# A change to a kernel

A Trainium2 kernel in raw Bass. Each change is traced through the code before it is run; then its result is given, and at the end why.

## The inputs

From the reference program:

~~~python
kernel_name = 'mk_decoder_postln_d4_seqx_r4_3a42c5'
~~~

The reference program's inputs, by name, type and shape:

~~~text
x: float32 [2, 1024, 256]
ctx_768: float32 [2, 154, 192]
mask_BxS2_bk0: bool [2, 154]
L0_attn_keys: float32 [4, 512, 256]
L0_attn_values: float32 [4, 512, 256]
L0_attn_attn_mask: bool [4, 512]
L0_attn_mu_r: float32 [256]
L0_attn_mu_k: float32 [256]
L0_attn_mu_v: float32 [256]
L0_attn_mu_g: float32 [256]
L0_attn_mu_a: float32 [256]
L0_attn_mu_d: float32 [256]
L0_attn_dA: float32 [256, 64]
L0_attn_dB: float32 [64, 256]
L0_attn_db: float32 [256]
L0_attn_aA: float32 [256, 64]
L0_attn_aB: float32 [64, 256]
L0_attn_ab: float32 [256]
L0_attn_gA: float32 [256, 64]
L0_attn_gB: float32 [64, 256]
L0_attn_rW1: float32 [256, 307]
L0_attn_rb1: float32 [307]
L0_attn_rW2: float32 [307, 256]
L0_attn_rb2: float32 [256]
L0_attn_kW1: float32 [256, 307]
L0_attn_kb1: float32 [307]
L0_attn_kW2: float32 [307, 256]
L0_attn_kb2: float32 [256]
L0_attn_vW1: float32 [256, 307]
L0_attn_vb1: float32 [307]
L0_attn_vW2: float32 [307, 256]
L0_attn_vb2: float32 [256]
L0_attn_oW1: float32 [256, 307]
L0_attn_ob1: float32 [307]
L0_attn_oW2: float32 [307, 256]
L0_attn_ob2: float32 [256]
L0_attn_rem_mult: float32 [256]
L0_attn_iclr_mix: float32 [256]
L0_attn_bonus_mult: float32 [256]
L0_attn_ln_g: float32 [256]
L0_attn_ln_b: float32 [256]
L0_xattn_wq: float32 [256, 256]
L0_xattn_bq: float32 [256]
L0_xattn_wk: float32 [192, 256]
L0_xattn_bk: float32 [256]
L0_xattn_wv: float32 [192, 256]
L0_xattn_bv: float32 [256]
L0_xattn_wo: float32 [256, 256]
L0_xattn_bo: float32 [256]
L0_ffn_rms_weight: float32 [256]
L0_ffn_gate_w: float32 [8, 256]
L0_ffn_w1: float32 [8, 896, 256]
L0_ffn_w2: float32 [8, 256, 896]
L0_ffn_w3: float32 [8, 896, 256]
L1_attn_Wq: float32 [256, 256]
L1_attn_Wkv: float32 [256, 512]
L1_attn_q_g: float32 [16]
L1_attn_q_b: float32 [16]
L1_attn_k_g: float32 [16]
L1_attn_k_b: float32 [16]
L1_attn_Wwin: float32 [256, 32]
L1_attn_bwin: float32 [32]
L1_attn_Wout: float32 [256, 256]
L1_xattn_Wq: float32 [256, 256]
L1_xattn_bq: float32 [256]
L1_xattn_Wk: float32 [192, 256]
L1_xattn_bk: float32 [256]
L1_xattn_Wv: float32 [192, 256]
L1_xattn_bv: float32 [256]
L1_xattn_Wo: float32 [256, 256]
L1_xattn_bo: float32 [256]
L1_ffn_w1: float32 [1024, 256]
L1_ffn_b1: float32 [1024]
L1_ffn_w2: float32 [256, 1024]
L1_ffn_b2: float32 [256]
L2_attn_q_w: float32 [256, 256]
L2_attn_kv_w: float32 [32, 256]
L2_attn_proj_w: float32 [256, 256]
L2_attn_proj_b: float32 [256]
L2_xattn_Wq: float32 [256, 256]
L2_xattn_bq: float32 [256]
L2_xattn_Wk: float32 [192, 256]
L2_xattn_bk: float32 [256]
L2_xattn_Wv: float32 [192, 256]
L2_xattn_bv: float32 [256]
L2_ffn_rW1: float32 [256, 1024]
L2_ffn_rb1: float32 [1024]
L2_ffn_rW2: float32 [1024, 1024]
L2_ffn_rb2: float32 [1024]
L2_ffn_rW3: float32 [1024, 8]
L2_ffn_rb3: float32 [8]
L2_ffn_eW1: float32 [8, 256, 1024]
L2_ffn_eb1: float32 [8, 1024]
L2_ffn_eW2: float32 [8, 1024, 256]
L2_ffn_eb2: float32 [8, 256]
L3_attn_Wq: float32 [256, 256]
L3_attn_Wkv: float32 [128, 256]
L3_attn_Wproj: float32 [256, 256]
L3_xattn_ln_x_g: float32 [192]
L3_xattn_ln_x_b: float32 [192]
L3_xattn_ln_l_g: float32 [256]
L3_xattn_ln_l_b: float32 [256]
L3_xattn_qn_g: float32 [64]
L3_xattn_kn_g: float32 [64]
L3_xattn_Wq: float32 [256, 256]
L3_xattn_Wkv: float32 [512, 192]
L3_xattn_Wlkv: float32 [512, 256]
L3_xattn_Wo: float32 [256, 256]
L3_xattn_bo: float32 [256]
L3_ffn_W1: float32 [1024, 256]
L3_ffn_b1: float32 [1024]
L3_ffn_W2: float32 [256, 1024]
L3_ffn_b2: float32 [256]
~~~

## The kernel

This version passes the check below. Parts that the changes do not touch are left out, as marked.

~~~python
from contextlib import ExitStack, contextmanager
import numpy as np
import concourse.bass as bass
from concourse import mybir
F32 = mybir.dt.float32
BF16 = mybir.dt.bfloat16
I32 = mybir.dt.int32
U32 = mybir.dt.uint32
ALU = mybir.AluOpType
ACT = mybir.ActivationFunctionType
AX = mybir.AxisListType
P = 128
B, T, C = 2, 1024, 256
N = B * T
# ... lines 15 to 48 left out
            def sem(n):
                s = nc.alloc_semaphore(f"{name}_{n}")
                sems.append(s)
                return s
# ... lines 53 to 56 left out
class Signal:
    def __init__(self, sem, credit=CREDIT):
        self.sem, self.credit = sem, credit
    def start(self, e):
        e.sem_inc(self.sem, self.credit)
    def wait(self, e, n):
        e.wait_ge(self.sem, n + self.credit)
# ... lines 64 to 88 left out
        mean_ready, centred, squared_a, squared_v, summed, rooted, set_up, step, spread_out, applied = (sem(n) for n in (
            "mean_ready", "centred", "squared_a", "squared_v", "summed", "rooted", "set_up", "step", "spread_out", "applied"))
# ... lines 91 to 171 left out
    src = k.zT if src is None else src
    dst = k.xT if dst is None else dst
    units = [[(src[:, c, ts(t, TC)], dst[:, c, ts(t, TC)], c) for c in range(CH)] for t in range(NTC)]
    normalise(k, name, units, C, eps=eps, square_scale=1.0 / C, centre=centre, gain=gain, bias=bias)
def project(k, name, src, weights, ksizes, msizes, finish, engine, tokens=N, per_chunk=1, chunk=TC, loads=()):
# ... lines 177 to 219 left out
def attention(k, name, queries, kT, nkeys, values, store, heads, dim, bound=None, mask=None, pack=None, stage_values=None,
# ... lines 221 to 255 left out
    with k.sublayer(name) as (sb, sem):
# ... lines 257 to 266 left out
        names = ("q_staged", "s_ready", "s_ok", "s_max", "p_ready", "rest_ready", "t_ready", "taken_v", "taken_a", "pv_ready",
                 "inv_ready", "i_ready", "invT_ready", "r_ready", "scale_ready", "stored", "v_staged")
        (q_staged, s_ready, s_ok, s_max, p_ready, rest_ready, t_ready, taken_v, taken_a, pv_ready,
         inv_ready, i_ready, invT_ready, r_ready, scale_ready, stored, v_staged) = (Signal(sem(n)) for n in names)
# ... lines 271 to 284 left out
        def pipelined(e, lead, step):
            lead(0, 0)
            with e.Fori(0, ntiles // 2 - 1) as i:
                for u in range(2):
                    step(i * 2 + u, u, False)
            step(ntiles - 2, 0, False)
            step(ntiles - 1, 1, True)
        with nc.Block() as block:
# ... lines 293 to 300 left out
            def _(pool):
# ... lines 302 to 322 left out
                def step(t, u, last):
                    if not last:
# ... lines 325 to 331 left out
                pipelined(pool, stage_queries, step)
            @block.tensor
            def _(pe):
# ... lines 335 to 370 left out
                def multiply_banks(t, u, s):
                    hs, banks = sets[s]
                    last = first_bank[s + 1] - 1
# ... lines 374 to 382 left out
                    def make(slots):
                        if len(slots) < len(flat):
                            wait_taken(pe, t, first_bank[s] + slots[0] // 4)
                        else:
                            for n in range(first_bank[s], last + 1):
                                if n == last or by_act[n] != by_act[last]:
                                    wait_taken(pe, t, n)
                        if slots[0] == 0:
                            if s == 0:
                                stored.wait(pe, t)
# ... lines 393 to 404 left out
                def turn_inv(t):
                    inv_ready.wait(pe, t + 1)
                    if wide > 1:
                        stored.wait(pe, t)
# ... lines 409 to 418 left out
                def step(t, u, last):
                    g = 0
                    for s in range(NS):
                        scores = []
                        while not last and g < -(-G * (s + 1) // NS):
# ... lines 424 to 443 left out
                pipelined(pe, lambda t, u: [run(score_banks(t, u, g)) for g in range(G)], step)
            @block.scalar
            def _(act):
# ... lines 447 to 456 left out
                def step(t, u, last):
                    g = at = 0
                    for s in range(NS):
                        for b, bank in enumerate(sets[s][1]):
                            n = first_bank[s] + b
                            at = at if b else 0
                            while not last and b == scores_at and g < -(-G * (s + 1) // NS):
# ... lines 464 to 470 left out
                def take_scale(t):
                    r_ready.wait(act, t + 1)
                    stored.wait(act, t)
                    act.copy(scale[:], r_bank.rearrange("p (c q) -> p c q", c=CH)).then_inc(scale_ready.sem, 1)
                pipelined(act, lambda t, u: [exponentials(t, u, g) for g in range(G)], step)
            @block.vector
            def _(dve):
                for x in (s_ok, s_max, taken_v, inv_ready, invT_ready, stored):
# ... lines 479 to 489 left out
                def step(t, u, last):
# ... lines 491 to 494 left out
                    for s in range(NS):
                        for b, bank in enumerate(sets[s][1]):
                            n = first_bank[s] + b
                            at = at if b else 0
                            while not last and b == scores_at and g < -(-G * (s + 1) // NS):
# ... lines 500 to 508 left out
                    store(dve, ds((t + tile0) * P, P), o_bank.rearrange("p (c q) -> p c q", c=CH), scale[:]).then_inc(stored.sem, 1)
# ... lines 510 to 513 left out
                pipelined(dve, lambda t, u: [maxima(t, u, g) for g in range(G)], step)
# ... lines 515 to 573 left out
def square_projection(k, name, W, src, dst, bias=None, scale=None, residual=None):
# ... lines 575 to 635 left out
def token_major(k, name, src, weights, width, store, bias=None, tiles=TT):
# ... lines 637 to 674 left out
def channel_product(k, name, w, src, dst, tokens=N, m_tiles=CH, scale=None, chunk=TC):
# ... lines 676 to 782 left out
def more_constants():
# ... lines 784 to 796 left out
    moe = {
        "c_spare_rows": f32(NE * SE + np.arange(2 * TT)[None, :] * P + p[:, None]),
        "c_batch_slots": f32(np.broadcast_to(np.arange(TT) // TTB * CAP, (P, TT))),
        "c_slot_tiles": f32(np.broadcast_to(np.arange(NST), (P, NST))),
# ... lines 801 to 817 left out
def mlp(k, name, src, w1, hidden, b1, act_fn, w2, finish, extra=0):
# ... lines 819 to 821 left out
    with k.sublayer(name) as (sb, sem):
        h = sb("h", [P, 2, MH, TC])
        pre_ready, h_ready, out_ready, out_taken = (Signal(sem(n)) for n in ("pre_ready", "h_ready", "out_ready", "out_taken"))
# ... lines 825 to 866 left out
        summed, spread, step = sem("summed"), sem("spread"), sem("step")
# ... lines 868 to 883 left out
        step = sem("step")
# ... lines 885 to 911 left out
def bitlinear_ffn(k):
    nc = k.nc
    w = lambda n: k.inp[f"L1_ffn_{n}"]
    with ExitStack() as st:
# ... lines 916 to 929 left out
        with k.sublayer("L1f") as (sb, sem):
# ... lines 931 to 937 left out
            per_product = lambda n: [Signal(sem(f"{n}{p}")) for p in (1, 2)]
            sq_ready, sd_ready, vstep, q_ready, q_turned, qT_ready, product = (per_product(n) for n in (
                "sq_ready", "sd_ready", "vstep", "q_ready", "q_turned", "qT_ready", "product"))
            staged, x_turned, eps_set, pre_ready, gelu_ready, y_ready, y_turned, y_taken = (
                Signal(sem(n)) for n in ("staged", "x_turned", "eps_set", "pre_ready", "gelu_ready", "y_ready", "y_turned", "y_taken"))
# ... lines 943 to 946 left out
            def pipelined(e, lead, step):
                lead(0, 0)
                with e.Fori(0, TT // 2 - 1) as i:
                    for u in range(2):
                        step(i * 2 + u, u, True, True)
                step(TT - 2, 0, True, False)
                step(TT - 1, 1, False, False)
            with nc.Block() as block:
# ... lines 955 to 961 left out
                def _(pe):
# ... lines 963 to 1004 left out
                    pipelined(pe, lead, step)
                @block.scalar
                def _(act):
# ... lines 1008 to 1031 left out
                    pipelined(act, lead, step)
                @block.vector
                def _(dve):
# ... lines 1035 to 1091 left out
                    pipelined(dve, lead, step)
# ... lines 1093 to 1099 left out
        landed, ready, step, squared, rooted = sem("landed"), sem("ready"), sem("step"), sem("squared"), sem("rooted")
# ... lines 1101 to 1218 left out
NE = 8
# ... lines 1220 to 1226 left out
        step, landed, exp_ready = sem("step"), sem("landed"), sem("exp_ready")
# ... lines 1228 to 1261 left out
ST = 2 * P
NST = 2 * N // ST + NE
EW = 2 * CH * FI + MI * C
def assign_slots(k, first, second, slots, experts, rows_zeroed):
    nc = k.nc
    with k.sublayer("L0f_slots") as (sb, sem):
        before, ones, iota, row = sb("before", [P, P]), sb("ones", [P, P]), sb("iota", [P, NE]), sb("row", [P, 2])
        tiles = sb("tiles", [P, NST])
        both, rank, held, picked = sb("both", [P, TT, NE]), sb("rank", [P, TT, NE]), sb("held", [P, TT, NE]), sb("picked", [P, TT, NE])
        filled, used, start, slot_f = sb("filled", [P, NE, NE]), sb("used", [P, NE]), sb("start", [P, NE + 1]), sb("slot_f", [P, 2, TT])
        passed, expert_f = sb("passed", [P, NST, NE]), sb("expert_f", [P, NST])
        zero = sb("zero", [P, 2048])
        landed, step, counted, zero_set, zeroed = sem("landed"), sem("step"), sem("counted"), sem("zero_set"), sem("zeroed")
        flat = lambda v: v.rearrange("p t e -> p (t e)")
        by_last = lambda v, n: v.unsqueeze(1).broadcast_to([P, n, NE])
        PIECES = NST * ST * C // P // 2048
        with nc.Block() as block:
# ... lines 1279 to 1288 left out
            @block.tensor
            def _(pe):
                pe.wait_ge(landed, 80)
                pe.wait_ge(step, 1)
                pe.matmul(k.ps[0][:, :TT * NE], before[:], flat(both[:]), start=True, stop=True).then_inc(counted, 1)
                pe.matmul(k.ps[1][:, :TT * NE], ones[:], flat(both[:]), start=True, stop=True).then_inc(counted, 1)
            @block.vector
            def _(dve):
                n = [0]
                def chained(ins):
                    ins.then_inc(step, 1)
                    n[0] += 1
                    dve.wait_ge(step, n[0])
                chained(dve.tensor_tensor(both[:], first[:], second[:], ALU.add))
                dve.memset(zero[:], 0.0).then_inc(zero_set, 1)
                dve.wait_ge(landed, 80)
                dve.wait_ge(counted, 2)
                chained(dve.tensor_copy(flat(rank[:]), k.ps[0][:, :TT * NE]))
                chained(dve.tensor_copy(flat(held[:]), k.ps[1][:, :TT * NE]))
                for t in range(1, TT):
                    chained(dve.tensor_tensor(held[:, t, :], held[:, t, :], held[:, t - 1, :], ALU.add))
                chained(dve.tensor_tensor(rank[:, 1:, :], rank[:, 1:, :], held[:, :TT - 1, :], ALU.add))
                chained(dve.tensor_scalar(start[:, 0:NE], iota[:], float(ST), None, ALU.mult))
                chained(dve.tensor_tensor(filled[:], held[:, TT - 1, :].unsqueeze(2).broadcast_to([P, NE, NE]), by_last(start[:, 0:NE], NE), ALU.is_gt))
                chained(dve.tensor_reduce(used[:], filled[:], AX.X, ALU.add))
                chained(dve.memset(start[:, 0:1], 0.0))
                for e in range(NE):
                    chained(dve.tensor_tensor(start[:, e + 1:e + 2], start[:, e:e + 1], used[:, e:e + 1], ALU.add))
                chained(dve.tensor_tensor(passed[:], tiles[:].unsqueeze(2).broadcast_to([P, NST, NE]), by_last(start[:, 1:], NST), ALU.is_ge))
                chained(dve.tensor_reduce(expert_f[:], passed[:], AX.X, ALU.add))
                chained(dve.tensor_scalar(expert_f[:], expert_f[:], NE - 1.0, float(P), ALU.min, ALU.mult))
                chained(dve.tensor_scalar(expert_f[:], expert_f[:], row[:, 0:1], None, ALU.add))
                chained(dve.tensor_copy(experts[:], expert_f[:]))
                chained(dve.tensor_scalar(start[:], start[:], float(ST), None, ALU.mult))
                chained(dve.tensor_tensor(rank[:], rank[:], by_last(start[:, 0:NE], TT), ALU.add))
                for j, hot in enumerate((first, second)):
                    chained(dve.tensor_tensor(picked[:], rank[:], hot[:], ALU.mult))
                    chained(dve.tensor_reduce(slot_f[:, j, :], picked[:], AX.X, ALU.add))
                chained(dve.tensor_copy(slots[:], slot_f[:]))
def send_tokens(k, name, hT, slots, slot_rows):
    nc = k.nc
    with k.sublayer(f"{name}_send") as (sb, sem):
        rows = sb("rows", [P, TT, C])
        turned, copied, sent = sem("turned"), sem("copied"), sem("sent")
        with nc.Block() as block:
            @block.tensor
            def _(pe):
                for t in range(TT):
                    if t >= 8:
                        pe.wait_ge(copied, t - 7)
                    for c in range(CH):
                        mm = pe.transpose(k.ps[t % 8][:, ts(c, P)], hT[:, c, ts(t, P)], k.ident[:])
                    mm.then_inc(turned, 1)
            @block.vector
            def _(dve):
                for t in range(TT):
                    dve.wait_ge(turned, t + 1)
                    dve.tensor_copy(rows[:, t, :], k.ps[t % 8][:, :C]).then_inc(copied, 1)
            @block.gpsimd
            def _(pool):
                for t in range(TT):
                    pool.wait_ge(copied, t + 1)
                    for j in range(2):
                        pool.indirect_dma_start(slot_rows, bass.IndirectOffsetOnAxis(ap=slots[:, j, t:t + 1], axis=0), rows[:, t, :], None).then_inc(sent, 16)
                pool.wait_ge(sent, 16 * 2 * TT)
def expert_tiles(k, experts, slot_rows, out_rows):
    nc = k.nc
    with k.sublayer("L0f") as (sb, sem):
        w = sb("w", [P, 2, EW])
        w1, w3 = (w[:, :, a:a + CH * FI].rearrange("p u (c n) -> p u c n", c=CH) for a in (0, CH * FI))
        w2 = w[:, :, 2 * CH * FI:].rearrange("p u (m n) -> p u m n", m=MI)
        x, xc = sb("x", [P, 2, 2, C]), sb("xc", [P, 2, CH, ST])
        gated, inner_h, y = sb("gated", [P, 4, ST]), sb("inner_h", [P, 2, MI, ST]), sb("y", [P, 2, 2, C])
        x_turned, x_ready, up_ready, silu_ready, h_ready, out_ready, out_taken = (
            Signal(sem(n)) for n in ("x_turned", "x_ready", "up_ready", "silu_ready", "h_ready", "out_ready", "out_taken"))
        w_landed = [sem(f"w_landed{u}") for u in range(2)]
        x_landed = [Signal(sem(f"x_landed{u}")) for u in range(2)]
        stored = Signal(sem("stored"), credit=32)
        x_bank, out_bank = k.ps[4], (k.ps[5], k.ps[6])
        tile_rows = lambda rows, s: rows[ds(s * ST, ST), :].rearrange("(a p) n -> p a n", p=P)
        AHEAD = 4
        def pipelined(e, lead, step):
            lead(0, 0)
            with e.Fori(0, NST // 2 - 1) as i:
                for u in range(2):
                    step(i * 2 + u, i, u, False)
            step(NST - 2, NST // 2 - 1, 0, False)
            step(NST - 1, NST // 2 - 1, 1, True)
        def wait_h_bank(e, s, m):
            h_ready.wait(e, s * MI + m - 3 if m >= 4 else (s - 1) * MI + (m + 5 if m + 4 < MI else m + 1))
        with nc.Block() as block:
            @block.gpsimd
            def _(pool):
                for s in range(NST):
                    if s >= 2:
                        out_ready.wait(pool, s - 1)
                    pool.indirect_dma_start(w[:, s % 2, :], None, k.inp["L0_ffn_experts"],
                                            bass.IndirectOffsetOnAxis(ap=experts[:, s:s + 1], axis=0)).then_inc(w_landed[s % 2], 16)
            @block.sync
            def _(sp):
                for n in (*x_landed, stored):
                    n.start(sp)
                def load(s, u):
# ... lines 1392 to 1402 stand in the diff
                for n in (x_turned, up_ready, out_ready):
                    n.start(pe)
                def turn(s, i, u):
                    x_landed[u].wait(pe, (i + 1) * 16)
                    x_ready.wait(pe, s)
                    for a in range(2):
                        for c in range(CH):
                            mm = pe.transpose(x_bank[:, (2 * c + a) * P:(2 * c + a + 1) * P], x[:, u, a, ts(c, P)], k.ident[:])
                    mm.then_inc(x_turned.sem, 1)
                def step(s, i, u, last):
                    pe.wait_ge(w_landed[u], (i + 1) * 16)
                    x_ready.wait(pe, s + 1)
                    for m in range(MI):
                        if m == AHEAD and not last:
                            turn(s + 1, i + u, 1 - u)
                        wait_h_bank(pe, s, m)
                        for v, half in ((w1, 0), (w3, 1)):
                            for c in range(CH):
                                mm = pe.matmul(k.ps[m % 4][:, ts(half, ST)], v[:, u, c, ts(m, P)], xc[:, u, c, :], start=c == 0, stop=c == CH - 1)
                        mm.then_inc(up_ready.sem, 1)
                    out_taken.wait(pe, s - 1)
                    for a in range(2):
                        for m in range(MI):
                            if a == 0:
                                h_ready.wait(pe, s * MI + m + 1)
                            mm = pe.matmul(out_bank[u][:, ts(a, C)], inner_h[:, u, m, ts(a, P)], w2[:, u, m, :], start=m == 0, stop=m == MI - 1)
                    mm.then_inc(out_ready.sem, 1)
                pipelined(pe, lambda s, u: turn(s, 0, u), step)
            @block.scalar
            def _(act):
                silu_ready.start(act)
                out_taken.start(act)
                def step(s, i, u, last):
                    for m in range(MI):
                        up_ready.wait(act, s * MI + m + 1)
                        wait_h_bank(act, s, m)
                        act.activation(gated[:, m % 4, :], k.ps[m % 4][:, 0:ST], ACT.Silu).then_inc(silu_ready.sem, 1)
                    out_ready.wait(act, s + 1)
                    stored.wait(act, 16 * (s - 1))
                    act.copy(y[:, u].rearrange("p a n -> p (a n)"), out_bank[u]).then_inc(out_taken.sem, 1)
                pipelined(act, lambda s, u: None, step)
            @block.vector
            def _(dve):
                h_ready.start(dve)
                x_ready.start(dve)
                def take(s, u):
                    x_turned.wait(dve, s + 1)
                    up_ready.wait(dve, (s - 1) * MI if not isinstance(s, int) or s > 0 else -MI)
                    dve.tensor_copy(xc[:, u].rearrange("p c n -> p (c n)"), x_bank).then_inc(x_ready.sem, 1)
                def step(s, i, u, last):
                    out_ready.wait(dve, s - 1)
                    for m in range(MI):
                        if m == AHEAD and not last:
                            take(s + 1, 1 - u)
                        silu_ready.wait(dve, s * MI + m + 1)
                        dve.tensor_tensor(inner_h[:, u, m, :], k.ps[m % 4][:, ST:], gated[:, m % 4, :], ALU.mult).then_inc(h_ready.sem, 1)
                pipelined(dve, take, step)
def collect_tokens(k, name, slots, shares, out_rows, scale):
    nc = k.nc
    with k.sublayer(f"{name}_collect") as (sb, sem):
        y, first, total = sb("y", [P, TT, 2, C]), sb("first", [P, TT, C]), sb("total", [P, TT, C])
        landed, step, turned, added = [sem(f"landed{t}") for t in range(TT)], sem("step"), sem("turned"), sem("added")
        with nc.Block() as block:
            @block.gpsimd
            def _(pool):
                for t in range(TT):
                    for j in range(2):
                        pool.indirect_dma_start(y[:, t, j, :], None, out_rows, bass.IndirectOffsetOnAxis(ap=slots[:, j, t:t + 1], axis=0)).then_inc(landed[t], 16)
            @block.vector
            def _(dve):
                def add(t):
                    dve.wait_ge(turned, t + 1)
                    dve.scalar_tensor_tensor(k.zT[:, :, ts(t, P)], k.xT[:, :, ts(t, P)], scale, k.ps[t % 8][:, :C].rearrange("p (c q) -> p c q", c=CH),
                                             ALU.mult, ALU.add).then_inc(added, 1)
                for t in range(TT):
                    dve.wait_ge(landed[t], 32)
                    dve.tensor_scalar(first[:, t, :], y[:, t, 0, :], shares[:, 0, t:t + 1], None, ALU.mult).then_inc(step, 1)
                    dve.wait_ge(step, 2 * t + 1)
                    dve.scalar_tensor_tensor(total[:, t, :], y[:, t, 1, :], shares[:, 1, t:t + 1], first[:, t, :], ALU.mult, ALU.add).then_inc(step, 1)
                    if t:
                        add(t - 1)
                add(TT - 1)
            @block.tensor
            def _(pe):
                for t in range(TT):
                    pe.wait_ge(step, 2 * t + 2)
                    if t >= 8:
                        pe.wait_ge(added, t - 7)
                    for c in range(CH):
                        mm = pe.transpose(k.ps[t % 8][:, ts(c, P)], total[:, t, ts(c, P)], k.ident[:])
                    mm.then_inc(turned, 1)
def moe_top2(k):
    nc = k.nc
    w = lambda n: k.inp[f"L0_ffn_{n}"]
    slot_rows = nc.dram_tensor("L0f_slot_rows", (NST * ST, C), F32, kind="Internal").ap()
    out_rows = nc.dram_tensor("L0f_out_rows", (NST * ST, C), F32, kind="Internal").ap()
    with ExitStack() as st:
        def sbuf(n, shape, dt=F32):
            return st.enter_context(k.nc.sbuf_tensor(f"L0f_{n}", shape, dt))
        slots, experts, shares = sbuf("slots", [P, 2, TT], U32), sbuf("experts", [P, NST], U32), sbuf("shares", [P, 2, TT])
        with ExitStack() as inner:
            def tmp(n, shape):
                return inner.enter_context(k.nc.sbuf_tensor(f"L0f_{n}", shape, F32))
            hT = tmp("hT", [P, CH, N])
            gate, gain = tmp("gate", [P, CH, NE]), tmp("gain", [P, CH])
            logits, scores, share = tmp("logits", [P, TT, NE]), tmp("scores", [P, TT, NE]), tmp("share", [P, 2, TT, NE])
            first, second, total = tmp("first", [P, TT, NE]), tmp("second", [P, TT, NE]), tmp("total", [P, TT])
            load_all(k, "L0f_load", [(gate[:], by_rows(w("gate_w"))), (gain[:], by_channel(k, w("rms_weight")))])
            layernorm(k, "L0f_rms", eps=1e-6, src=k.xT, dst=hT, gain=gain, centre=False)
            token_major(k, "L0f_gate", lambda c, t: hT[:, c, ts(t, P)], lambda c: gate[:, c, :], NE,
                        lambda e, t, ps: e.tensor_copy(logits[:, t, :], ps))
            top_two(k, "L0f_top", logits, first, second, scores)
            with k.sublayer("L0f_sh") as (_, sem):
                step = sem("step")
                with nc.Block() as block:
                    @block.vector
                    def _(dve):
# ... lines 1520 to 1532 left out
        expert_tiles(k, experts, slot_rows, out_rows)
        collect_tokens(k, "L0f", slots, shares, out_rows, 2.0)
    layernorm(k, "L0f_ln")
CAP = 160
SE = B * CAP
CHUNK = [(0, P), (P, P), (2 * P, SE - 2 * P)]
def router(k, logits):
    nc = k.nc
    w = lambda n: k.inp[f"L2_ffn_{n}"]
    with k.sublayer("L2r") as (sb, sem):
# ... lines 1543 to 1546 left out
        product, relu_ready, gate_ready, gate_taken = (Signal(sem(n)) for n in ("product", "relu_ready", "gate_ready", "gate_taken"))
# ... lines 1548 to 1593 left out
                gate_taken.start(dve)
                with dve.Fori(0, NTC) as i:
                    gate_ready.wait(dve, i + 1)
                    dve.tensor_copy(logits[:].rearrange("p t e -> p (t e)")[:, ts(i, TC // P * NE)], k.ps[4][:, :TC // P * NE]).then_inc(gate_taken.sem, 1)
def assign_capped_slots(k, first, second, scores, slots, sources, shares, rows_zeroed):
    nc = k.nc
    with k.sublayer("L2f_slots") as (sb, sem):
        before, ones, iota, spare, batch = sb("before", [P, P]), sb("ones", [P, P]), sb("iota", [P, NE]), sb("spare", [P, 2, TT]), sb("batch", [P, TT])
        both, place, held, picked = (sb(n, [P, TT, NE]) for n in ("both", "place", "held", "picked"))
        placed, expert, keep, slot = (sb(n, [P, 2, TT]) for n in ("placed", "expert", "keep", "slot"))
        PIECES = 5
        zero = sb("zero", [P, NE * SE * C // P // PIECES])
        landed, step, counted, zero_set, zeroed = sem("landed"), sem("step"), sem("counted"), sem("zero_set"), sem("zeroed")
        with nc.Block() as block:
            @block.sync
            def _(sp):
                for dst, src in ((before[:], "c_before"), (ones[:], "c_ones"), (iota[:], "c_iota8"), (spare[:].rearrange("p j t -> p (j t)"), "c_spare_rows"),
                                 (batch[:], "c_batch_slots")):
                    sp.dma_start(dst, k.inp[src]).then_inc(landed, 16)
                sp.wait_ge(zero_set, 1)
                whole = rows_zeroed.rearrange("(p a) n -> p (a n)", p=P)
                for n in range(PIECES):
                    sp.dma_start(whole[:, ts(n, zero.shape[-1])], zero[:]).then_inc(zeroed, 16)
                sp.wait_ge(zeroed, 16 * PIECES)
            @block.tensor
            def _(pe):
                pe.wait_ge(landed, 80)
                pe.wait_ge(step, 1)
                for n, weights in enumerate((before, ones)):
                    pe.matmul(k.ps[n][:, :TT * NE], weights[:], both[:].rearrange("p t e -> p (t e)"), start=True, stop=True).then_inc(counted, 1)
            @block.vector
            def _(dve):
                n = [0]
                def chained(ins):
                    ins.then_inc(step, 1)
                    n[0] += 1
                    dve.wait_ge(step, n[0])
                chained(dve.tensor_tensor(both[:], first[:], second[:], ALU.add))
                dve.memset(zero[:], 0.0).then_inc(zero_set, 1)
                dve.wait_ge(landed, 80)
                dve.wait_ge(counted, 2)
                flat = lambda v: v.rearrange("p t e -> p (t e)")
                chained(dve.tensor_copy(flat(place[:]), k.ps[0][:, :TT * NE]))
                chained(dve.tensor_copy(flat(held[:]), k.ps[1][:, :TT * NE]))
                in_batch = lambda v: v.rearrange("p (b t) e -> p b t e", b=B)
                for t in range(1, TTB):
                    now, last = (in_batch(held[:])[:, :, x, :] for x in (t, t - 1))
                    chained(dve.tensor_tensor(now, now, last, ALU.add))
                later = in_batch(place[:])[:, :, 1:, :]
                for b in range(B):
                    chained(dve.tensor_tensor(later[:, b], later[:, b], in_batch(held[:])[:, b, :TTB - 1, :], ALU.add))
                for j, hot in enumerate((first, second)):
                    for of, dst in ((place[:], placed), (scores[:], shares), (iota[:].unsqueeze(1).broadcast_to([P, TT, NE]), expert)):
                        chained(dve.tensor_tensor(picked[:], of, hot[:], ALU.mult))
                        chained(dve.tensor_reduce(dst[:, j, :], picked[:], AX.X, ALU.add))
                chained(dve.tensor_scalar(keep[:], placed[:], float(CAP), None, ALU.is_lt))
                chained(dve.tensor_tensor(shares[:], shares[:], keep[:], ALU.mult))
                chained(dve.scalar_tensor_tensor(slot[:], expert[:], float(SE), placed[:], ALU.mult, ALU.add))
                chained(dve.tensor_tensor(slot[:], slot[:], batch[:].unsqueeze(1).broadcast_to([P, 2, TT]), ALU.add))
                chained(dve.tensor_tensor(slot[:], slot[:], keep[:], ALU.mult))
                chained(dve.tensor_copy(sources[:], slot[:]))
                chained(dve.tensor_scalar(keep[:], keep[:], -1.0, 1.0, ALU.mult, ALU.add))
                chained(dve.tensor_tensor(keep[:], keep[:], spare[:], ALU.mult))
                chained(dve.tensor_tensor(slot[:], slot[:], keep[:], ALU.add))
                chained(dve.tensor_copy(slots[:], slot[:]))
def capped_experts(k, slot_rows, out_rows):
    nc = k.nc
    w = lambda n: k.inp[f"L2_ffn_{n}"]
    with k.sublayer("L2f") as (sb, sem):
        w1, w2 = sb("w1", [P, 2, CH, HID]), sb("w2", [P, 2, MH8, C])
        b1, b2 = sb("b1", [P, NE * MH8]), sb("b2", [1, 2, C])
        x, xc = sb("x", [P, 2, 3, C]), sb("xc", [P, 2, CH, SE])
        inner_h, y = sb("inner_h", [P, MH8, SE]), sb("y", [P, 2, 3, C])
        const_landed = sem("const_landed")
        w_landed = [sem(f"w_landed{u}") for u in range(2)]
        x_landed = [Signal(sem(f"x_landed{u}")) for u in range(2)]
        x_turned, x_ready, up_ready, h_ready, out_ready, out_taken = (
            Signal(sem(n)) for n in ("x_turned", "x_ready", "up_ready", "h_ready", "out_ready", "out_taken"))
        stored = Signal(sem("stored"), credit=64)
        x_bank = (k.ps[4], k.ps[5])
        out_bank = [k.ps[6][:, :C], k.ps[6][:, C:], k.ps[7][:SE - 2 * P, :C]]
        AHEAD = 4
        def pipelined(e, lead, step):
            lead(0, 0)
            with e.Fori(0, NE // 2 - 1) as i:
                for u in range(2):
                    step(i * 2 + u, i, u, False)
            step(NE - 2, NE // 2 - 1, 0, False)
            step(NE - 1, NE // 2 - 1, 1, True)
        def halves(rows, buf, e):
            return ((rows[ds(e * SE, 2 * P), :].rearrange("(a p) n -> p a n", p=P), buf[:, 0:2, :]),
                    (rows[ds(e * SE + 2 * P, SE - 2 * P), :], buf[:SE - 2 * P, 2, :]))
        with nc.Block() as block:
            @block.sync
            def _(sp):
                for n in (*x_landed, stored):
                    n.start(sp)
                sp.dma_start(b1[:], k.inp["L2_ffn_eb1_cols"]).then_inc(const_landed, 16)
                def load(e, u):
                    x_turned.wait(sp, e - 1)
# ... lines 1694 to 1705 stand in the diff
                for e in range(NE):
                    u = e % 2
                    if e >= 2:
                        out_ready.wait(pool, e - 1)
                    pool.dma_start(w1[:, u], w("eW1")[e:e + 1].rearrange("o (c p) n -> p (o c) n", p=P)).then_inc(w_landed[u], 16)
                    pool.dma_start(w2[:, u], w("eW2")[e:e + 1].rearrange("o (c p) n -> p (o c) n", p=P)).then_inc(w_landed[u], 16)
                    pool.dma_start(b2[:, u], w("eb2")[e:e + 1, :]).then_inc(w_landed[u], 16)
            @block.tensor
            def _(pe):
                for n in (x_turned, up_ready, out_ready):
                    n.start(pe)
                def turn(e, i, u):
                    x_landed[u].wait(pe, (i + 1) * 32)
                    x_ready.wait(pe, e)
                    for c in range(CH):
                        for a, (s0, sn) in enumerate(CHUNK):
                            mm = pe.transpose(x_bank[c][:, s0:s0 + sn], x[:sn, u, a, ts(c, P)], k.ident[:sn, :sn])
                    mm.then_inc(x_turned.sem, 1)
                def step(e, i, u, last):
                    pe.wait_ge(w_landed[u], (i + 1) * 48)
                    x_ready.wait(pe, e + 1)
                    for m in range(MH8):
                        if m == AHEAD and not last:
                            turn(e + 1, i + u, 1 - u)
                        h_ready.wait(pe, e * MH8 + m - 3)
                        for c in range(CH):
                            mm = pe.matmul(k.ps[m % 4][:, :SE], w1[:, u, c, ts(m, P)], xc[:, u, c, :], start=c == 0, stop=c == CH - 1)
                        mm.then_inc(up_ready.sem, 1)
                    out_taken.wait(pe, e)
                    for a, (s0, sn) in enumerate(CHUNK):
                        for m in range(MH8):
                            if a == 0:
                                h_ready.wait(pe, e * MH8 + m + 1)
                            pe.matmul(out_bank[a], inner_h[:, m, s0:s0 + sn], w2[:, u, m, :], start=m == 0, stop=False)
                        mm = pe.matmul(out_bank[a], k.ones_row[:, :sn], b2[:, u, :], start=False, stop=True)
                    mm.then_inc(out_ready.sem, 1)
                pipelined(pe, lambda e, u: turn(e, 0, u), step)
            @block.scalar
            def _(act):
                h_ready.start(act)
                act.wait_ge(const_landed, 16)
                def step(e, i, u, last):
                    out_ready.wait(act, e)
                    for m in range(MH8):
                        up_ready.wait(act, e * MH8 + m + 1)
                        act.activation(inner_h[:, m, :], k.ps[m % 4][:, :SE], ACT.Relu, bias=b1[:, ds(e * MH8 + m, 1)]).then_inc(h_ready.sem, 1)
                pipelined(act, lambda e, u: None, step)
            @block.vector
            def _(dve):
                x_ready.start(dve)
                out_taken.start(dve)
                def take(e, u):
                    x_turned.wait(dve, e + 1)
                    out_ready.wait(dve, e - 1)
                    for c in range(CH):
                        d = dve.tensor_copy(xc[:, u, c, :], x_bank[c][:, :SE])
                    d.then_inc(x_ready.sem, 1)
                def step(e, i, u, last):
                    if not last:
                        take(e + 1, 1 - u)
                    out_ready.wait(dve, e + 1)
                    stored.wait(dve, 32 * (e - 1))
                    dve.tensor_copy(y[:, u, 0:2, :].rearrange("p a n -> p (a n)"), k.ps[6])
                    dve.tensor_copy(y[:SE - 2 * P, u, 2, :], out_bank[2]).then_inc(out_taken.sem, 1)
                pipelined(dve, take, step)
def capacity_moe(k):
    nc = k.nc
    slot_rows = nc.dram_tensor("L2f_slot_rows", (NE * SE + 2 * N, C), F32, kind="Internal").ap()
    out_rows = nc.dram_tensor("L2f_out_rows", (NE * SE, C), F32, kind="Internal").ap()
    with ExitStack() as st:
        def sbuf(n, shape, dt=F32):
            return st.enter_context(k.nc.sbuf_tensor(f"L2f_{n}", shape, dt))
        slots, sources, shares = sbuf("slots", [P, 2, TT], U32), sbuf("sources", [P, 2, TT], U32), sbuf("shares", [P, 2, TT])
        with ExitStack() as inner:
            logits, scores, first, second = (inner.enter_context(k.nc.sbuf_tensor(f"L2f_{n}", [P, TT, NE], F32))
                                             for n in ("logits", "scores", "first", "second"))
            router(k, logits)
            top_two(k, "L2f_top", logits, first, second, scores)
            assign_capped_slots(k, first, second, scores, slots, sources, shares, slot_rows[0:NE * SE, :])
        send_tokens(k, "L2f", k.xT, slots, slot_rows)
        capped_experts(k, slot_rows, out_rows)
        collect_tokens(k, "L2f", sources, shares, out_rows, 1.0)
    layernorm(k, "L2f_ln")
def elementwise(k, name, ops):
    nc = k.nc
    with k.sublayer(name) as (sb, sem):
        step = sem("step")
        with nc.Block() as block:
            def program(engine):
                def _(e):
                    for n, (at, op) in enumerate(ops):
                        if at == engine:
                            if n:
                                e.wait_ge(step, n)
                            op(e).then_inc(step, 1)
                return _
            block.vector(program("vector"))
            block.scalar(program("scalar"))
TAPS = 17
PADT = T + TAPS - 1
def sliding(window, taps, width):
    (ps, pn), (s, n) = window.ap
    return bass.AP(window.tensor, window.offset, [[ps, pn], [s, taps], [s, width]])
def local_attention(k):
    nc = k.nc
    w = lambda n: k.inp[f"L1_attn_{n}"]
    with ExitStack() as st:
        def sbuf(n, shape):
            return st.enter_context(k.nc.sbuf_tensor(f"L1a_{n}", shape, F32))
        qT = sbuf("qT", [P, CH, N])
        kp, vp = sbuf("kp", [P, CH, B, PADT]), sbuf("vp", [P, CH, B, PADT])
        penalty = sbuf("penalty", [P, TT, TAPS * H])
        with ExitStack() as inner:
            def tmp(n, shape):
                return inner.enter_context(k.nc.sbuf_tensor(f"L1a_{n}", shape, F32))
            wkv, win, bwin, cols, rel = tmp("wkv", [P, CH, 2 * C]), tmp("win", [P, CH, 2 * H]), tmp("bwin", [1, 2 * H]), tmp("cols", [P, 4]), tmp("rel", [P, TAPS])
            wq = tmp("wq", [P, CH, C])
            wp = tmp("wp", [P, TT, 2 * H])
            load_all(k, "L1a_load", [(wkv[:], by_rows(w("Wkv"))), (win[:], by_rows(w("Wwin"))), (bwin[:], w("bwin").rearrange("(a n) -> a n", a=1)),
                                     (cols[:], k.inp["L1_attn_head_cols"]), (rel[:], k.inp["c_rel"]), (wq[:], by_rows(w("Wq")))])
            with nc.Block() as block:
                @block.vector
                def _(dve):
                    dve.memset(kp[:], 0.0)
                    dve.memset(vp[:], 0.0)
            pad = TAPS // 2
            for n, m0, dst in (("q", 0, None), ("k", 0, kp), ("v", CH, vp)):
                for b in range(B):
                    lo = b * T
                    src = lambda c, tok: k.xT[:, c, lo:lo + T][:, tok]
                    if dst is None:
                        place = lambda m, tok: qT[:, m, lo:lo + T][:, tok]
                        weight = lambda c, m: wq[:, c, ts(m, P)]
                    else:
                        place = lambda m, tok: dst[:, m, b, pad:pad + T][:, tok]
                        weight = lambda c, m: wkv[:, c, ts(m0 + m, P)]
                    project(k, f"L1a_{n}{b}", src, weight, [P] * CH, [P] * CH,
                            lambda e, m, ps, tok: e.activation(place(m, tok), ps, ACT.Silu), "scalar", tokens=T)
            copy_all(k, "L1a_cols", [], [lambda e: e.tensor_scalar(cols[:, 0:2], cols[:, 0:2], D ** -0.5, None, ALU.mult)])
            for n, a, parts in (("q", 0, [qT[:, c, ts(t, TC)] for c in range(CH) for t in range(NTC)]),
# ... lines 1846 to 1864 left out
        for b in range(B):
            with k.sublayer(f"L1a{b}") as (sb, sem):
# ... lines 1867 to 1871 left out
                landed, turned, attnT_ready = sem("landed"), Signal(sem("turned")), Signal(sem("attnT_ready"))
                staged_qk, staged_v, qk_ready, s_ready, vstep, sub_ready, exp_ready, attn_ready, spread_ready, pv_ready, out_ready = (
                    Signal(sem(n)) for n in ("staged_qk", "staged_v", "qk_ready", "s_ready", "vstep", "sub_ready", "exp_ready", "attn_ready", "spread_ready", "pv_ready", "out_ready"))
# ... lines 1875 to 1879 left out
                def pipelined(e, step):
                    with e.Fori(0, TTB // 2 - 1) as i:
                        for u in range(2):
                            step(i * 2 + u, u, True, True)
                    step(TTB - 2, 0, True, False)
                    step(TTB - 1, 1, False, False)
                with nc.Block() as block:
# ... lines 1887 to 1902 left out
                    def _(pe):
# ... lines 1904 to 1938 left out
                        pipelined(pe, step)
                    @block.scalar
                    def _(act):
# ... lines 1942 to 1964 left out
                        pipelined(act, step)
                    @block.vector
                    def _(dve):
# ... lines 1968 to 1999 left out
                        pipelined(dve, step)
# ... lines 2001 to 2035 left out
def time_mlp(k, prefix, src, dst, mu=True, residual=None):
# ... lines 2037 to 2061 left out
def low_rank(k, prefix, dst, bias=None):
# ... lines 2063 to 2081 left out
def state_scan(k, rows, out_rows):
# ... lines 2083 to 2085 left out
    outs = out_rows.rearrange("(s j) t -> s j t", j=D)
    with k.sublayer("L0s") as (sb, sem):
# ... lines 2088 to 2096 left out
        step = sem("step")
        landed = [Signal(sem(f"landed{u}")) for u in range(2)]
        pick_landed = sem("pick_landed")
        add_ready, hist_ready, read_ready, sum_ready, out_ready = (
            Signal(sem(n)) for n in ("add_ready", "hist_ready", "read_ready", "sum_ready", "out_ready"))
        stored = Signal(sem("stored"), credit=32)
# ... lines 2103 to 2106 left out
        with nc.Block() as block:
            @block.sync
            def _(sp):
                sp.dma_start(pick[:], k.inp["c_bh"]).then_inc(pick_landed, 16)
                for s in (*landed, stored):
                    s.start(sp)
                def load(i, u):
                    n = i * 2 + u
                    hist_ready.wait(sp, n - 1)
                    read_ready.wait(sp, n - 1)
                    add_ready.wait(sp, n - 1)
                    for g in range(KG):
                        p = slice(g * BH, (g + 1) * BH)
                        for a, src in enumerate(by_j):
                            sp.dma_start(jin[p, u, a], src[:, :, ds(n * SC, SC)]).then_inc(landed[u].sem, 16)
                        for a, src in enumerate(by_k):
                            sp.dma_start(kin[p, u, a], src[:, g * KD:(g + 1) * KD, ds(n * SC, SC)]).then_inc(landed[u].sem, 16)
                def store(i, u):
                    n = i * 2 + u
                    out_ready.wait(sp, (n + 1) * NH)
                    sp.dma_start(outs[:, :, ds(n * SC, SC)], out[:, u]).then_inc(stored.sem, 16)
                load(0, 0)
                load(0, 1)
                with sp.Fori(0, NSC // 2 - 1) as i:
                    for u in range(2):
                        store(i, u)
                        load(i + 1, u)
                for u in range(2):
                    store(NSC // 2 - 1, u)
                stored.wait(sp, 16 * NSC)
# ... lines 2137 to 2176 left out
            def _(act):
                out_ready.start(act)
                with act.Fori(0, NSC // 2) as i:
                    for u in range(2):
                        n = i * 2 + u
                        stored.wait(act, (n - 1) * 16)
# ... lines 2183 to 2186 left out
            def _(dve):
# ... lines 2188 to 2190 left out
                with dve.Fori(0, NSC // 2) as i:
                    for u in range(2):
# ... lines 2193 to 2198 left out
                        for t in range(SC):
# ... lines 2200 to 2212 left out
                            last = dve.tensor_tensor(hist[:, u, t], t_c[:], t_d[:], ALU.subtract)
                            last.then_inc(step, 1)
# ... lines 2215 to 2280 left out
def decoder_program(nc, inputs, out, sublayers=SUBLAYERS):
    k = Core(nc, inputs)
    with k.stack:
# ... lines 2284 to 2286 left out
        stored = nc.alloc_semaphore("stored")
        with nc.Block() as block:
            @block.sync
            def _(sp):
                sp.dma_start(by_rows(out), k.xT[:]).then_inc(stored, 16)
                sp.wait_ge(stored, 16)
# ... lines 2293 to 2363 left out
~~~

## The check

Each version is built for the chip and then run in the instruction-level simulator with its race detector on. The run must end, and the outputs must be finite and agree with the reference within bounds. A version can fail by a data race, a semaphore race, a deadlock, NaN or inf, wrong values, a read of memory that it has not written, or a refusal by the build. The simulator fills memory that was never written with NaN and refuses most reads of bytes that still belong to an earlier tile. The race detector takes semaphore waits and drains, with what follows from them, as order. Queue order serves between TensorE's matmuls and transposes, except in the row-tile case below; on another engine it does not order a compute instruction's write after an earlier compute instruction's read, whatever the distance. It also counts as data races, when nothing orders them, two engines on one PSUM bank and 32-partition quadrant, reads included; two matmuls from different row tiles of one tiling mode into one bank and quadrant; and two Pool instructions in which different Q7 cores both read or both write the same 16 partitions, the cores being counted from each operand's start partition. A wait on an engine's compute instruction covers its earlier compute instructions. Most reads of SBUF or PSUM bytes last written under another tensor's name are refused, padding included.

## Change 1, to the kernel above

~~~diff
--- before.py
+++ after.py
@@ -1392,11 +1392,13 @@
                     x_turned.wait(sp, s - 1)
                     sp.dma_start(x[:, u], tile_rows(slot_rows, s)).then_inc(x_landed[u].sem, 16)
                 def step(s, i, u, last):
-                    if not last:
-                        load(s + 1, 1 - u)
+                    if not isinstance(s, int):
+                        load(s + 2, u)
                     out_taken.wait(sp, s + 1)
                     sp.dma_start(tile_rows(out_rows, s), y[:, u]).then_inc(stored.sem, 16)
-                pipelined(sp, load, step)
+                load(0, 0)
+                load(1, 1)
+                pipelined(sp, lambda s, u: None, step)
                 stored.wait(sp, 16 * NST)
             @block.tensor
             def _(pe):
@@ -1694,12 +1696,14 @@
                     for src, dst in halves(slot_rows, x[:, u], e):
                         sp.dma_start(dst, src).then_inc(x_landed[u].sem, 16)
                 def step(e, i, u, last):
-                    if not last:
-                        load(e + 1, 1 - u)
+                    if not isinstance(e, int):
+                        load(e + 2, u)
                     out_taken.wait(sp, e + 1)
                     for dst, src in halves(out_rows, y[:, u], e):
                         sp.dma_start(dst, src).then_inc(stored.sem, 16)
-                pipelined(sp, load, step)
+                load(0, 0)
+                load(1, 1)
+                pipelined(sp, lambda s, u: None, step)
                 stored.wait(sp, 32 * NE)
             @block.gpsimd
             def _(pool):
~~~

### Trace

1. The diff, hunk by hunk.
   - Hunk 1 (`expert_tiles`, SP program): inside `step`, `load(s + 1, 1 - u)` under `if not last` becomes `load(s + 2, u)` under `if not isinstance(s, int)`. It touches `x[:, u]`, `slot_rows`, `x_turned`, `x_landed[u]`.
   - Hunk 1, end: `pipelined(sp, load, step)` becomes `load(0, 0)`, `load(1, 1)`, then `pipelined` with an empty lead.
   - Hunk 2 (`capped_experts`, SP program): the same two edits, with two DMAs per load, `x[:, u]` of shape [P, 3, C] and `x_landed[u]` at 32 per load.

2. Is every tile loaded exactly once? N = 2·1024 = 2048, ST = 256, NE = 8, so NST = 2·2048/256 + 8 = 24. `with e.Fori(0, NST // 2 - 1)` runs i = 0..10, and `step(i * 2 + u, i, u, False)` covers s = 0..21. There s is an expression over a loop register, not a Python int; `take` in the same function relies on that distinction with `not isinstance(s, int) or s > 0`. The loop therefore loads 2..23. The tail calls `step(NST - 2, ...)` and `step(NST - 1, ...)` pass ints 22 and 23 and load nothing. With loads 0 and 1 ahead, that gives 0..23 once each. The slot is u = s % 2, and s + 2 has the same parity, so `load(s + 2, u)` picks the slot the tile had before. The highest row is 23·256 + 255 = 6143, inside NST·ST = 6144.

3. May load s + 2 overwrite `x[:, u]` while tile s is still read? `x_turned.wait(sp, s - 1)` in `load`, called with s + 2, waits for s + 1 plus credit, meaning turns 0..s are counted. Each `turn` does four transposes from `x[:, u, a, ts(c, P)]`, with `mm.then_inc(x_turned.sem, 1)` on the last.
   - First trip: load 2 waits for count 1, which is turn 0, the only reader of tile 0.
   - Middle: s = 10, load 12 waits for 11, so turn 10 is done.
   - Last: s = 21, load 23 waits for 22, so turn 21 is done.
   The Trainium skill's TensorE page states that matmuls start and complete in program order, and the transposes are matmuls, so the increment on the last one covers the earlier reads. No other instruction reads `x`. The overwrite is ordered.

4. Is `load(1, 1)` safe before any turn? It waits for 0 plus credit, which `n.start(pe)` supplies, and slot 1 has no earlier reader in this block. It reads `slot_rows` at the position where `load(0, 0)` already did. The earlier load 1 stood in step 0 before that step's `out_taken.wait`, behind the same x_turned target, so no producer wait has been dropped with the move.

5. Can two loads mix on one `x_landed[u]`? The Trainium skill's DMA page warns that two DMAs in flight on one semaphore can satisfy a wait with partial increments. Loads s and s + 2 share it. Load s + 2 is issued after turn s, and turn s first did `x_landed[u].wait(pe, (i + 1) * 16)`. The indices are: lead turn(0, 0, 0) waits 16 on slot 0. PE step 0 calls turn(1, 0, 1), 16 on slot 1. Step 1 calls turn(2, 1, 0), 32 on slot 0. Step 22 calls turn(23, 11, 1), 192 on slot 1, which is twelve loads of 16. Each wait above credit is met only by the full landing, before the next load on that semaphore goes out. Loads of different parity use different semaphores. The same chain orders the two DMA writes to one slot.

6. Does SP now wait for something that needs SP? In step s it waits x_turned s + 1, then out_taken s + 1, then stores s. Turn s runs in PE step s - 1 (turn 0 in the lead) and needs load s, issued in SP step s - 2 or up front.
   - s = 0: turn 0 needs only load 0 and the starting credits. Then out_taken 1 needs PE step 0, which contains turn 1, needing load 1, already issued.
   - s = 10: PE step 10 contains turn 11, needing load 11, issued in SP step 9 before store 9. ACT step 10 waits stored 16·9, that is stores 0..8, which SP issued before reaching step 10.
   - s = 21: load 23 waits turn 21, which ran in PE step 20. SP step 22 only waits out_taken 23, and PE step 22's turn 23 has load 23 issued.
   No cycle appears.

7. Do the stores gain a race? `y[:, u]` is written by ACT after `stored.wait(act, 16 * (s - 1))`, and store s follows out_taken s + 1. Stores s - 2 and s - 1 could be in flight together on `stored`. Does the diff remove an order that kept them apart? The old step s put the load of s + 1 before store s, with x_turned at s. The new step s puts the load of s + 2 there, with x_turned at s + 1. Neither waits on `stored`, and out_taken s + 1 already implied turn s + 1. The order among stores, and between stores and the ACT copy, keeps exactly its earlier waits.

8. Does earlier arrival let `turn` run too early on `x_bank`? `x_ready.wait(pe, s)` in `turn` still holds it until DVE copied tile s - 1 out of bank 4. `xc` is still guarded in `take` by `up_ready`. Those waits, rather than a late load, order the bank and `xc`.

9. Capped experts, NE = 8: the loop runs i = 0..2, e = 0..5, loads 2..7; tails 6 and 7 are ints without loads. CAP = 160, SE = 320, so load 7 ends at row 2559 of a tensor with 2560 + 4096. Load e + 2 waits x_turned e + 1, after turn e, which waited `x_landed[u]` at (i + 1)·32 for both DMAs. Turn 7 waits 4·32 = 128, four loads on slot 1. The third chunk writes and reads 64 partitions only, as before. The other slot has its own semaphore. SP's final `stored.wait(sp, 32 * NE)` still counts 16 DMAs of 16. Deadlock: turn e + 1 in PE step e needs load e + 1, issued at step e - 1 or up front, so step 6's turn 7 uses load 7 from SP step 5.

10. Build matters: `ds((e + 2) * SE, ...)` is the same affine form with a larger constant, shapes and memory are unchanged, and the empty lead returns None. `step`'s `last` argument is merely unused.

11. Weighing: the riskiest access is the load of s + 2 into the slot tile s just left; `x_turned.wait(sp, s - 1)` with s + 2 substituted closes it. The prefetch depth equals the two slots and no fault was found. The forecast is a pass.

Verdict before the run: it passes the check (chance of passing: 95 in 100).

### Result

The version failed with a semaphore race.

~~~text
SemaphoreRace: Activation (I-9039) waits for semaphore $112 L0f_stored >= 384, which can be met by SP (I-8525) (incremented it to 384) and also by SP (I-8529) (incremented it to 400): on hardware the wait may pass after either.
~~~

## Trying a fix

Less the credit of 32, 384 means stores 0..21: the Activation wait of tile 23. Store 21 (I-8525) brings the count to 384, store 22 (I-8529) to 400. Store 22 waits only for `out_taken`, so both can be in flight and mix increments. Before, load 23 followed store 21 on SP's queue and landed before turn 23, hence before store 22. `load(s + 2, u)` puts load 23 ahead of store 21, and no later load exists. Earlier Activation waits still follow a load issued behind the stores they count. Step 7 overlooked this order. In `capped_experts`, DVE's last wait likewise counts stores of 0..5 while expert 6's are uncounted. One cure is for SP to see earlier stores complete before issuing the next; waiting there keeps the prefetch.

~~~diff
--- before.py
+++ after.py
@@ -1396,4 +1396,5 @@
                         load(s + 2, u)
                     out_taken.wait(sp, s + 1)
+                    stored.wait(sp, 16 * s)
                     sp.dma_start(tile_rows(out_rows, s), y[:, u]).then_inc(stored.sem, 16)
                 load(0, 0)
@@ -1700,4 +1701,5 @@
                         load(e + 2, u)
                     out_taken.wait(sp, e + 1)
+                    stored.wait(sp, 32 * e)
                     for dst, src in halves(out_rows, y[:, u], e):
                         sp.dma_start(dst, src).then_inc(stored.sem, 16)
~~~

Before store s, SP waits for 16·s plus 32, exactly stores 0..s-1; before expert e's pair, 32·e plus 64. Nothing later has been issued then, so these counts are unambiguous, and each new increment follows all those that the Activation or DVE wait counts. At zero the starting credit suffices. Issued stores need no other engine to complete, so no cycle arises, and no memory is added. The remaining risk is a different fault hidden behind this message. Chance of passing: 92 in 100.

The patched version passed the check.

The run confirms that this message is gone and that no other fault showed; the patched version was not run on a chip. The patch cures the fault: store 22 is issued only after store 21 has completed. Waiting so before every store is too wide: this cure needs that wait only before store 22 and expert 6's pair. Elsewhere it gives up overlapping stores. No message names `capped_experts`: its fault is read from the code, and its hunk was not tested alone.

## Why change 1 failed

The deciding rule is that an uncounted increment can race with a wait for a count only when it is ordered neither after that wait nor after the increments counted. The Trainium skill's DMA page gives the ground: a DMA's engines finish independently, so two in flight on one semaphore mix. The landing of a load queued behind the store gave that order before. A chip is exposed: ACT could overwrite `y[:, 1]` while store 21 reads it.

The trace in hindsight. Step 7 went wrong: "The order among stores, and between stores and the ACT copy, keeps exactly its earlier waits." It compared only the explicit waits and noted that two stores could be in flight, without asking which increments could meet ACT's threshold. It also left out the order that passes through a load's landing: `x_landed[u].wait` in `turn`, then PE, then ACT. Step 6 had the needed fact, that load 11 goes out "in SP step 9 before store 9". Formerly load 11 went out in step 10, after store 9, the latest store that ACT's step 11 waits for. At step 11, load 12 still covers store 9 through turn 12 in PE step 11; the last step has no such load. Step 5 applied the DMA page's warning to `x_landed` and never to `stored`. Step 9 counted the final total of `stored` in `capped_experts` but never visited DVE's `stored.wait(dve, 32 * (e - 1))`. Step 11's "no fault was found" falls with step 7. The slot, turn and deadlock counts in steps 2, 3 and 6 hold on recount.

To carry over. When a prefetch moves a load ahead of a store on the same issuing queue, recheck every wait on the store's semaphore: the load's landing may have been what ordered the earlier store. For each wait that is not on the final total, ask whether a DMA that it does not count can supply part of the count before those that it counts have landed.
